# A change to a kernel

A Trainium2 kernel in Tile. Each change is traced through the code before it is run; then its result is given, and at the end why.

## The inputs

The reference program's inputs, by name, type and shape:

~~~text
x: float32 [1, 256, 256, 128]
L0_conv_ln_scale: float32 [128]
L0_conv_ln_bias: float32 [128]
L0_conv_Wq: float32 [128, 128]
L0_conv_Wk: float32 [128, 128]
L0_conv_Wv: float32 [128, 128]
L0_conv_Wb: float32 [128, 4]
L0_conv_Wg: float32 [128, 128]
L0_conv_Wo: float32 [128, 128]
L1_conv_Wf: float32 [128, 128]
L1_conv_bf: float32 [128]
L1_conv_Wi: float32 [128, 128]
L1_conv_bi: float32 [128]
L1_conv_Wd: float32 [128, 128]
L1_conv_bd: float32 [128]
L1_conv_A_real: float32 [64, 7, 7]
L1_conv_A_imag: float32 [64, 7, 7]
L1_conv_B_real: float32 [64, 7, 7]
L1_conv_B_imag: float32 [64, 7, 7]
L2_conv_ln_in_w: float32 [128]
L2_conv_ln_in_b: float32 [128]
L2_conv_p_in_w: float32 [256, 128]
L2_conv_g_in_w: float32 [256, 128]
L2_conv_ln_out_w: float32 [128]
L2_conv_ln_out_b: float32 [128]
L2_conv_p_out_w: float32 [128, 128]
L2_conv_g_out_w: float32 [128, 128]
L3_conv_kernel: float32 [3, 3, 128, 128]
L3_conv_bias: float32 [128]
L3_conv_W: float32 [128, 128]
~~~

## The kernel

This version passes the check below.

~~~python
import math
from contextlib import ExitStack
import numpy as np
import concourse.bass as bass
from concourse import mybir
from concourse._compat import with_exitstack
F32 = mybir.dt.float32
AF = mybir.ActivationFunctionType
ALU = mybir.AluOpType
AX = mybir.AxisListType
PSUM = bass.MemoryType.PSUM
DRAM = bass.MemoryType.DRAM
NOSYNC = mybir.DependencyInfo(mybir.DependencyClass.NoSync, mybir.DependencyReason.DATA)
P = 128
N = 256
NPIX = N * N
NCH = NPIX // 512
NH, HD = 4, 32
KS = 7
HC = P // 2
LN_EPS = 1e-5
LN_EXP = "natural_log_exp_and_others"
EXP_TANH = "exp_and_others"
class Kernel:
    def __init__(self, tc, ins, out):
        self.tc, self.nc, self.out = tc, tc.nc, out
        self.i = ins
        self.last = {}
    def chain(self, key, ins):
        prev = self.last.get(key)
        if prev is not None:
            self.tc.add_manual_dep(ins.ins, prev, NOSYNC, reason=key)
        self.last[key] = ins.ins.name
        return ins
    def act(self, out, in_, func, bias=0.0, scale=1.0, **kw):
        return self.nc.scalar.activation(out, in_, func, bias=bias, scale=scale, **kw)
    def table(self, name, key="table"):
        return self.chain(key, self.nc.scalar.preload_act_table_set(name))
    def mm(self, out, lhsT, rhs, start=True, stop=True):
        return self.nc.tensor.matmul(out, lhsT, rhs, start=start, stop=stop)
    def column(self, pool, src, name):
        t = pool.tile([src.shape[0], 1], F32, name=name)
        self.nc.sync.dma_start(t, src.rearrange("(c o) -> c o", o=1))
        return t
    def load(self, pool, src, name):
        t = pool.tile(list(src.shape), F32, name=name)
        self.nc.sync.dma_start(t, src)
        return t
    def group_affine(self, pool, psum, stats, group, tag):
        nc = self.nc
        mv = pool.tile([P, 2], F32, name=f"mv{tag}")
        nc.vector.bn_aggr(mv, stats)
        pm = psum.tile([P, 2], F32, name=f"pm{tag}", tag="gn")
        self.mm(pm[:, 0:1], group, mv[:, 0:1])
        mg = pool.tile([P, 1], F32, name=f"mg{tag}")
        nc.vector.tensor_copy(mg, pm[:, 0:1])
        d = pool.tile([P, 1], F32, name=f"gd{tag}")
        nc.vector.tensor_sub(d, mv[:, 0:1], mg)
        v = pool.tile([P, 1], F32, name=f"gv{tag}")
        nc.vector.scalar_tensor_tensor(v, d, d, mv[:, 1:2], ALU.mult, ALU.add)
        pv = psum.tile([P, 2], F32, name=f"pv{tag}", tag="gn")
        self.mm(pv[:, 0:1], group, v)
        sd = pool.tile([P, 1], F32, name=f"sd{tag}")
        self.chain("table", self.act(sd, pv[:, 0:1], AF.Sqrt, bias=self.eps))
        ab = pool.tile([P, 2], F32, name=f"ab{tag}")
        nc.vector.reciprocal(ab[:, 0:1], sd)
        nc.vector.scalar_tensor_tensor(ab[:, 1:2], mg, -1.0, ab[:, 0:1], ALU.mult, ALU.mult)
        return ab
    def centering(self, pool, psum, ab, tag):
        lc = pool.tile([P, P], F32, name=f"lc{tag}")
        self.nc.vector.tensor_scalar_mul(lc, self.cmat, ab[:, 0:1])
        pc = psum.tile([P, 2], F32, name=f"pc{tag}", tag="gn")
        self.mm(pc[:, 0:1], self.cmat, ab[:, 1:2])
        cb = pool.tile([P, 1], F32, name=f"cb{tag}")
        self.nc.vector.tensor_copy(cb, pc[:, 0:1])
        return lc, cb
    def layer_norm(self, out, src, lc, cb, work, psum, key):
        nc = self.nc
        n = src.shape[-1]
        zc = psum.tile([P, n], F32, name="zc", tag="zc")
        self.mm(zc, lc, src)
        sq = work.tile([P, n], F32, name="sq", tag="sq")
        self.act(sq, zc, AF.Square, bias=cb)
        var = psum.tile([P, n], F32, name="var", tag="var")
        self.mm(var, self.omat, sq)
        rs = work.tile([P, n], F32, name="rs", tag="rs")
        self.chain(key, self.act(rs, var, AF.Ln, bias=self.eps))
        self.chain(key, self.act(rs, rs, AF.Exp, scale=-0.5))
        nc.vector.scalar_tensor_tensor(out, zc, cb, rs, ALU.add, ALU.mult)
    def constants(self, pool):
        nc = self.nc
        self.ident = self.load(pool, self.i["c_ident"], "ident")
        self.cmat = self.load(pool, self.i["c_center"], "cmat")
        self.omat = self.load(pool, self.i["c_mean"], "omat")
        self.g4 = self.load(pool, self.i["c_group4"], "g4")
        self.g8 = self.load(pool, self.i["c_group8"], "g8")
        self.eps = pool.tile([P, 1], F32, name="eps")
        nc.vector.memset(self.eps, LN_EPS)
        self.eps8 = pool.tile([P, 1], F32, name="eps8")
        nc.vector.memset(self.eps8, 1e-8)
        self.zero = pool.tile([P, 1], F32, name="zero")
        nc.vector.memset(self.zero, 0.0)
        self.one = pool.tile([P, 1], F32, name="one")
        nc.vector.memset(self.one, 1.0)
    def transpose_in(self, xT, stats):
        nc, tc = self.nc, self.tc
        x = self.i["x"].rearrange("b h w c -> (b h w) c")
        with ExitStack() as c:
            io = c.enter_context(tc.tile_pool(name="p0", bufs=3))
            ps = c.enter_context(tc.tile_pool(name="p0s", bufs=3, space=PSUM))
            for b in range(NPIX // 1024):
                xin = io.tile([P, 8, P], F32, name="xin")
                nc.sync.dma_start(xin, x[b * 1024:(b + 1) * 1024].rearrange("(p t) c -> p t c", t=8))
                xo = io.tile([P, P, 8], F32, name="xo")
                pt = ps.tile([P, 8, P], F32, name="pt")
                for t in range(8):
                    nc.tensor.transpose(pt[:, t, :], xin[:, t, :], self.ident)
                for h in range(2):
                    o, i = xo[:, :, 4 * h:4 * h + 4], pt[:, 4 * h:4 * h + 4, :].rearrange("c t p -> c p t")
                    if h:
                        nc.scalar.copy(o, i)
                    else:
                        nc.vector.tensor_copy(o, i)
                xf = xo.rearrange("c p t -> c (p t)")
                for h in range(2):
                    nc.vector.bn_stats(stats[:, 2 * b + h, :], xf[:, h * 512:(h + 1) * 512])
                nc.gpsimd.dma_start(xT[:, b * 1024:(b + 1) * 1024], xf)
    def attention(self, xT, x1T, znT, biasD, stats0, stats1):
        nc, tc, I = self.nc, self.tc, self.i
        with ExitStack() as c:
            wp = c.enter_context(tc.tile_pool(name="aw", bufs=1))
            with ExitStack() as c1:
                ps0 = c1.enter_context(tc.tile_pool(name="awp", bufs=2, space=PSUM))
                ab = self.group_affine(wp, ps0, stats0, self.g4, "0")
                lc, cb = self.centering(wp, ps0, ab, "0")
                lns = self.column(wp, I["L0_conv_ln_scale"], "lns")
                lnb = self.column(wp, I["L0_conv_ln_bias"], "lnb")
                w, wb, raws = {}, {}, {}
                self.lnb = lnb
                for nm, f in (("q", -1.0 / math.sqrt(HD)), ("k", 1.0), ("v", 1.0), ("g", 1.0), ("b", -1.0)):
                    raw = raws[nm] = self.load(wp, I["L0_conv_W" + nm], "raw" + nm)
                    m = raw.shape[1]
                    pb = ps0.tile([P, 2], F32, name="pb" + nm, tag="gn")
                    self.mm(pb[:m, 0:1], raw, lnb)
                    wb[nm] = wp.tile([m, 1], F32, name="wb" + nm)
                    nc.vector.tensor_scalar_mul(wb[nm], pb[:m, 0:1], 0.5 if nm == "g" else f)
                    w[nm] = wp.tile([P, m], F32, name="w" + nm)
                    nc.vector.tensor_scalar(w[nm], raw, lns, f, ALU.mult, ALU.mult)
                wb["gn"] = wp.tile([P, 1], F32, name="wbgn")
                nc.vector.tensor_scalar_mul(wb["gn"], wb["g"], -2.0)
                vbl = wp.tile([P, P], F32, name="vbl")
                nc.vector.tensor_copy(vbl, lnb.to_broadcast([P, P]))
                pvb = ps0.tile([P, P], F32, name="pvb")
                self.mm(pvb, vbl, raws["v"])
                vb = wp.tile([P, P], F32, name="vb")
                nc.vector.tensor_copy(vb, pvb)
                wo = {"f": self.load(wp, I["L0_conv_Wo"], "wo"), "h": wp.tile([P, P], F32, name="woh")}
                nc.vector.tensor_scalar_mul(wo["h"], wo["f"], 0.5)
            with ExitStack() as c1:
                io = c1.enter_context(tc.tile_pool(name="a1", bufs=3))
                work = c1.enter_context(tc.tile_pool(name="a1w", bufs=3))
                ps = c1.enter_context(tc.tile_pool(name="a1s", bufs=2, space=PSUM))
                self.table(LN_EXP)
                for b in range(NPIX // 1024):
                    xin = io.tile([P, 1024], F32, name="xin")
                    nc.sync.dma_start(xin, xT[:, b * 1024:(b + 1) * 1024])
                    zn = io.tile([P, 1024], F32, name="zn")
                    bi = io.tile([NH, 1024], F32, name="bi")
                    for h in range(2):
                        s = slice(h * 512, (h + 1) * 512)
                        self.layer_norm(zn[:, s], xin[:, s], lc, cb, work, ps, "table")
                        pb = ps.tile([NH, 512], F32, name="pbias")
                        self.mm(pb, w["b"], zn[:, s])
                        nc.vector.tensor_scalar_add(bi[:, s], pb, wb["b"])
                    nc.gpsimd.dma_start(znT[:, b * 1024:(b + 1) * 1024], zn)
                    nc.gpsimd.dma_start(biasD[:, b * 1024:(b + 1) * 1024], bi)
            flag = self.bounded(wp, raws, w, wb)
            self.last = {}
            with tc.If(flag > 0) as small:
                self.attend_bounded(xT, x1T, znT, biasD, w, wb, vb, wo, stats1)
            self.last = {}
            with small.Else():
                self.attend_any(xT, x1T, znT, biasD, w, wb, wo, stats1)
            self.last = {}
    def bounded(self, wp, raws, w, wb):
        nc, tc = self.nc, self.tc
        V = nc.vector
        with ExitStack() as c:
            sp = c.enter_context(tc.tile_pool(name="bd", bufs=1))
            ps = c.enter_context(tc.tile_pool(name="bdp", bufs=1, space=PSUM))
            m32 = self.load(sp, self.i["c_block32"], "m32")
            wide = sp.tile([P, P], F32, name="wide")
            V.tensor_copy(wide.rearrange("c (h d) -> c h d", h=NH), w["b"].unsqueeze(2).to_broadcast([P, NH, HD]))
            bcol = {}
            sums = sp.tile([P, 8], F32, name="sums")
            junk = sp.tile([P, P], F32, name="junk")
            gram = {}
            for nm, t in (("q", w["q"]), ("k", w["k"]), ("g", w["g"]), ("b", wide)):
                pg = ps.tile([P, P], F32, name="gram" + nm)
                self.mm(pg, t, t)
                gram[nm] = sp.tile([P, P], F32, name="gr" + nm)
                V.tensor_copy(gram[nm], pg)
            V.tensor_tensor(junk, gram["q"], gram["k"], ALU.mult)
            V.tensor_tensor(junk, junk, m32, ALU.mult)
            V.tensor_reduce(sums[:, 0:1], junk, AX.X, ALU.add)
            for n, nm in ((1, "q"), (2, "k"), (5, "g"), (6, "b")):
                j2 = sp.tile([P, P], F32, name="j" + nm)
                V.tensor_tensor(j2, gram[nm], self.ident, ALU.mult)
                V.tensor_reduce(sums[:, n:n + 1], j2, AX.X, ALU.add)
            V.tensor_tensor(sums[:, 3:4], wb["q"], wb["q"], ALU.mult)
            V.tensor_tensor(sums[:, 4:5], wb["k"], wb["k"], ALU.mult)
            pb = ps.tile([P, 2], F32, name="pbw")
            rawb = sp.tile([P, P], F32, name="rawb")
            V.tensor_copy(rawb.rearrange("c (h d) -> c h d", h=NH), raws["b"].unsqueeze(2).to_broadcast([P, NH, HD]))
            self.mm(pb[:, 0:1], rawb, self.lnb)
            cst = sp.tile([P, 2], F32, name="cst")
            V.tensor_copy(cst[:, 0:1], pb[:, 0:1])
            V.tensor_copy(cst[:, 1:2], wb["g"])
            c2 = sp.tile([P, 2], F32, name="c2")
            V.tensor_tensor(c2, cst, cst, ALU.mult)
            ph = ps.tile([P, 5], F32, name="phs")
            self.mm(ph, m32, sums[:, 0:5])
            hs = sp.tile([P, 5], F32, name="hs5")
            V.tensor_copy(hs, ph)
            t = sp.tile([P, 8], F32, name="terms")
            V.tensor_scalar_mul(t[:, 0:1], hs[:, 0:1], float(P * P))
            V.tensor_tensor(t[:, 1:2], hs[:, 1:2], hs[:, 4:5], ALU.mult)
            V.tensor_tensor(t[:, 2:3], hs[:, 2:3], hs[:, 3:4], ALU.mult)
            V.tensor_scalar_mul(t[:, 1:3], t[:, 1:3], float(P))
            V.tensor_tensor(t[:, 3:4], hs[:, 3:4], hs[:, 4:5], ALU.mult)
            V.tensor_scalar_mul(t[:, 4:6], sums[:, 5:7], float(P))
            V.tensor_copy(t[:, 6:8], c2)
            self.chain("table", self.act(t, t, AF.Sqrt))
            tot = sp.tile([P, 1], F32, name="tot")
            V.tensor_reduce(tot, t, AX.X, ALU.add)
            pt = ps.tile([1, P], F32, name="ptot")
            nc.tensor.transpose(pt, tot, self.ident)
            top = sp.tile([1, 2], F32, name="top")
            V.tensor_reduce(top[:, 0:1], pt, AX.X, ALU.max)
            V.tensor_scalar(top[:, 1:2], top[:, 0:1], 30.0, 0.0, ALU.is_lt, ALU.add)
            fl = wp.tile([1, 1], mybir.dt.int32, name="flag")
            V.tensor_copy(fl, top[:, 1:2])
            return nc.values_load(fl[0:1, 0:1])
    def attend_bounded(self, xT, x1T, znT, biasD, w, wb, vb, wo, stats1):
        nc, tc = self.nc, self.tc
        V = nc.vector
        with ExitStack() as c:
            cp = c.enter_context(tc.tile_pool(name="f0", bufs=1))
            tab = nc.scalar.preload_act_table_set(LN_EXP)
            def act(*a, **k):
                ins = self.act(*a, **k)
                tc.add_manual_dep(ins.ins, tab.ins.name, NOSYNC, reason="table")
                return ins
            ones = cp.tile([P, HD], F32, name="ones")
            V.memset(ones, 1.0)
            bT = cp.tile([P, NH, 2, N], F32, name="bT")
            with ExitStack() as c1:
                bp = c1.enter_context(tc.tile_pool(name="f1", bufs=1))
                ps = c1.enter_context(tc.tile_pool(name="f1s", bufs=2, space=PSUM))
                bias = bp.tile([P, 2, NH, N], F32, name="bias")
                for jc in range(2):
                    nc.sync.dma_start(bias[:, jc], biasD.rearrange("h (j k) -> j h k", k=N)[jc * P:(jc + 1) * P])
                for h in range(NH):
                    pt = ps.tile([P, 2, 2, P], F32, name="pbt")
                    for kc in range(2):
                        for jc in range(2):
                            nc.tensor.transpose(pt[:, kc, jc, :], bias[:, jc, h, kc * P:(kc + 1) * P], self.ident)
                    V.tensor_copy(bT[:, h].rearrange("p k j -> p (k j)"), pt.rearrange("p k a j -> p (k a j)"))
            io = c.enter_context(tc.tile_pool(name="f2", bufs=2))
            pj = c.enter_context(tc.tile_pool(name="f3", bufs=3))
            hp = c.enter_context(tc.tile_pool(name="f4", bufs=2))
            ps = c.enter_context(tc.tile_pool(name="f5", bufs=2, space=PSUM))
            loaded, t, e, nd, dn, og, x1s = {}, {}, {}, {}, {}, {}, {}
            def chunk(rp):
                m = rp // 2
                if m not in loaded:
                    cols = slice(m * 1024, m * 1024 + 1024)
                    zn = io.tile([P, 1024], F32, name="zn2")
                    nc.sync.dma_start(zn, znT[:, cols])
                    xr = io.tile([P, 1024], F32, name="xr", bufs=3)
                    nc.sync.dma_start(xr, xT[:, cols])
                    loaded[m] = zn, xr
                s = slice((rp % 2) * 512, (rp % 2) * 512 + 512)
                return tuple(x[:, s] for x in loaded[m])
            def project(rp, nm):
                if rp >= N // 2:
                    return
                z = chunk(rp)[0]
                o = pj.tile([P, 4, P] if nm == "v" else [P, 512], F32, name="t" + nm)
                if nm == "v":
                    pv = ps.tile([P, 4, P], F32, name="ppv", tag="pj")
                    for ch in range(4):
                        self.mm(pv[:, ch, :], z[:, ch * P:(ch + 1) * P], w["v"])
                    V.tensor_tensor(o, pv, vb.unsqueeze(1).to_broadcast([P, 4, P]), ALU.add)
                else:
                    pp = ps.tile([P, 512], F32, name="pp" + nm, tag="pj")
                    self.mm(pp, w[nm], z)
                    if nm == "g":
                        act(o, pp, AF.Exp, bias=wb["gn"], scale=-1.0)
                    else:
                        self.act(o, pp, AF.Identity, bias=wb[nm])
                t[rp, nm] = o
            def score(i, p2):
                if i >= N:
                    return
                q, k, r = t[i // 2, "q"], t[i // 2, "k"], i % 2
                sc = ps.tile([P, 2, 2, N], F32, name="sc", tag="sc")
                for kc in range(2):
                    for hh in range(2):
                        hs = slice((2 * p2 + hh) * HD, (2 * p2 + hh + 1) * HD)
                        self.mm(sc[:, hh, kc, :], k[hs, r * N + kc * P:r * N + (kc + 1) * P], q[hs, r * N:(r + 1) * N])
                x = hp.tile([P, 2, 2, N], F32, name="e", bufs=7)
                V.tensor_tensor(x, sc, bT[:, 2 * p2:2 * p2 + 2], ALU.add)
                act(x, x, AF.Exp, scale=-1.0)
                e[i, p2] = x
            def values(i):
                v, r = t[i // 2, "v"], i % 2
                nd[i] = ps.tile([P, 2, N], F32, name="nd", tag="nd")
                for n in range(2):
                    for kc in range(2):
                        for h in range(NH):
                            hs = slice(h * HD, (h + 1) * HD)
                            lhs = ones if n else v[:, 2 * r + kc, hs]
                            self.mm(nd[i][hs, n, :], lhs, e[i, h // 2][:, h % 2, kc, :], start=kc == 0, stop=kc == 1)
                d = dn[i] = hp.tile([P, N], F32, name="dn")
                V.scalar_tensor_tensor(d, t[i // 2, "g"][:, r * N:(r + 1) * N], 1.0, nd[i][:, 1, :], ALU.add, ALU.mult)
                act(d, d, AF.Ln)
                act(d, d, AF.Exp, scale=-1.0)
            def divide(i):
                if i < 0:
                    return
                if i % 2 == 0:
                    og[i // 2] = pj.tile([P, 512], F32, name="og")
                rows = slice((i % 2) * N, (i % 2 + 1) * N)
                V.tensor_tensor(og[i // 2][:, rows], nd[i][:, 0, :], dn[i], ALU.mult)
            def output(rp):
                if rp < 0:
                    return
                xr = chunk(rp)[1]
                if rp % 2 == 0:
                    x1s[rp // 2] = io.tile([P, 1024], F32, name="x1")
                x1 = x1s[rp // 2]
                s = slice((rp % 2) * 512, (rp % 2) * 512 + 512)
                px = ps.tile([P, 512], F32, name="px", tag="pj")
                self.mm(px, wo["f"], og[rp])
                V.tensor_tensor(x1[:, s], px, xr, ALU.add)
                V.bn_stats(stats1[:, rp, :], x1[:, s])
                if rp % 2 == 1:
                    nc.gpsimd.dma_start(x1T[:, (rp - 1) * 512:(rp + 1) * 512], x1)
            for rp in range(2):
                for nm in "qkgv":
                    project(rp, nm)
            for i in range(2):
                for p2 in range(2):
                    score(i, p2)
            for i in range(N):
                score(i + 2, 0)
                divide(i - 1)
                project(i // 2 + 2, "g" if i % 2 else "q")
                score(i + 2, 1)
                project(i // 2 + 2, "v" if i % 2 else "k")
                values(i)
                if i % 2 == 0:
                    output(i // 2 - 1)
            divide(N - 1)
            output(N // 2 - 1)
    def attend_any(self, xT, x1T, znT, biasD, w, wb, wo, stats1):
        nc, tc = self.nc, self.tc
        with ExitStack() as c:
            cp = c.enter_context(tc.tile_pool(name="g0", bufs=1))
            bias = cp.tile([P, 2, NH, N], F32, name="bias")
            for jc in range(2):
                nc.sync.dma_start(bias[:, jc], biasD.rearrange("h (j k) -> j h k", k=N)[jc * P:(jc + 1) * P])
            io = c.enter_context(tc.tile_pool(name="a2", bufs=2))
            pj = c.enter_context(tc.tile_pool(name="a2w", bufs=2))
            hp = c.enter_context(tc.tile_pool(name="a2h", bufs=4))
            ps = c.enter_context(tc.tile_pool(name="a2s", bufs=2, space=PSUM))
            with tc.For_i(0, N // 2) as rp:
                zn = io.tile([P, 512], F32, name="zn2")
                nc.sync.dma_start(zn, znT[:, bass.ds(rp * 512, 512)])
                xr = io.tile([P, 512], F32, name="xr")
                nc.sync.dma_start(xr, xT[:, bass.ds(rp * 512, 512)])
                x1 = io.tile([P, 512], F32, name="x1")
                self.attend(rp, zn, xr, x1, w, wb, wo["h"], bias, pj, hp, ps, stats1)
                nc.sync.dma_start(x1T[:, bass.ds(rp * 512, 512)], x1)
    def attend(self, rp, zn, xr, x1, w, wb, wo, bias, pj, hp, ps, stats1):
        nc = self.nc
        z = zn
        proj = {}
        for nm in ("q", "k", "g"):
            pp = ps.tile([P, 512], F32, name="pp" + nm, tag="pj")
            self.mm(pp, w[nm], z)
            t = pj.tile([P, 512], F32, name="t" + nm)
            if nm == "q":
                self.act(t, pp, AF.Identity, bias=wb["q"])
            elif nm == "k":
                nc.vector.tensor_scalar_add(t, pp, wb["k"])
            else:
                self.act(t, pp, AF.Tanh, bias=wb["g"], scale=0.5)
                nc.vector.tensor_scalar_add(t, t, 1.0)
            proj[nm] = t
        pv = ps.tile([P, 4, P], F32, name="ppv", tag="pj")
        for ch in range(4):
            self.mm(pv[:, ch, :], z[:, ch * P:(ch + 1) * P], w["v"])
        v = pj.tile([P, 4, P], F32, name="tv")
        nc.scalar.copy(v, pv)
        q, k = proj["q"], proj["k"]
        po = ps.tile([P, 2, N], F32, name="po", tag="po", bufs=1)
        for r in range(2):
            for h in range(NH):
                hs = slice(h * HD, (h + 1) * HD)
                sc = ps.tile([P, 2, N], F32, name="sc", tag="sc", bufs=3)
                for jc in range(2):
                    c0 = r * N + jc * P
                    self.mm(sc[:, jc, :], q[hs, c0:c0 + P], k[hs, r * N:(r + 1) * N])
                st = hp.tile([P, 2, N], F32, name="st")
                nc.vector.tensor_tensor(st, sc, bias[:, :, h, :], ALU.add)
                nm = hp.tile([P, 2], F32, name="nm")
                nc.vector.tensor_reduce(nm, st, AX.X, ALU.min)
                su = hp.tile([P, 2], F32, name="su")
                for jc in range(2):
                    self.act(st[:, jc, :], st[:, jc, :], AF.Exp, bias=nm[:, jc:jc + 1], scale=-1.0,
                             accum_out=su[:, jc:jc + 1])
                nc.vector.reciprocal(su, su)
                dg = hp.tile([P, 2, P], F32, name="dg")
                for jc in range(2):
                    nc.vector.tensor_scalar_mul(dg[:, jc, :], self.ident, su[:, jc:jc + 1])
                pe = ps.tile([P, 2, N], F32, name="pe", tag="pe")
                for kc in range(2):
                    for jc in range(2):
                        self.mm(pe[:, kc, jc * P:(jc + 1) * P], st[:, jc, kc * P:(kc + 1) * P], dg[:, jc, :])
                at = hp.tile([P, 2, N], F32, name="at")
                if h % 2:
                    nc.scalar.copy(at, pe)
                else:
                    nc.vector.tensor_copy(at, pe)
                for kc in range(2):
                    self.mm(po[hs, r, :], v[:, 2 * r + kc, hs], at[:, kc, :], start=kc == 0, stop=kc == 1)
        og = pj.tile([P, 512], F32, name="og")
        nc.vector.scalar_tensor_tensor(og, po.rearrange("c r j -> c (r j)"), wb["v"], proj["g"], ALU.add, ALU.mult)
        px = ps.tile([P, 512], F32, name="px", tag="pj")
        self.mm(px, wo, og)
        nc.vector.tensor_tensor(x1, px, xr, ALU.add)
        nc.vector.bn_stats(stats1[:, bass.ds(rp, 1), :].rearrange("p a b -> p (a b)"), x1)
    def spectra(self, HD_, name):
        nc, tc, I = self.nc, self.tc, self.i
        with ExitStack() as c:
            sp = c.enter_context(tc.tile_pool(name=name, bufs=1))
            ps = c.enter_context(tc.tile_pool(name=name + "s", bufs=2, space=PSUM))
            tu = self.load(sp, I["c_rows"], "tu")
            H = sp.tile([46, N, HC], F32, name="H")
            for n, (re, im) in enumerate((("A_real", "A_imag"), ("B_real", "B_imag"))):
                kr, ki = (I["L1_conv_" + x].rearrange("c p q -> p c q") for x in (re, im))
                ka = sp.tile([3 * KS, HC, 2 * KS], F32, name=f"ka{n}")
                nc.vector.memset(ka, 0.0)
                for p0, q0, src in ((0, 0, kr), (0, KS, ki), (KS, 0, ki), (2 * KS, KS, kr)):
                    nc.sync.dma_start(ka[p0:p0 + KS, :, q0:q0 + KS], src)
                o = 32 * n
                for c0 in range(0, HC, 4):
                    ph = ps.tile([P, 4, N], F32, name="ph", tag=f"ph{n}")
                    for cc in range(4):
                        self.mm(ph[o:o + 2 * KS, cc, :], ka[:, c0 + cc, :], tu)
                    dst = H[o:o + 2 * KS, :, c0:c0 + 4].rearrange("q u c -> q c u")
                    if n:
                        nc.scalar.copy(dst, ph[o:o + 2 * KS])
                    else:
                        nc.vector.tensor_copy(dst, ph[o:o + 2 * KS])
                nc.sync.dma_start(HD_[n], H[o:o + 2 * KS])
    def recurrence(self, x1T, x2T, HD_, stats1, statsR, statsI):
        nc, tc, I = self.nc, self.tc, self.i
        with ExitStack() as c:
            wp = c.enter_context(tc.tile_pool(name="rw", bufs=1))
            ev = wp.tile([46, 2 * N], F32, name="ev")
            for o in (0, 32):
                nc.sync.dma_start(ev[o:o + 2 * KS], I["c_cols"])
            gw, gb = {}, {}
            with tc.tile_pool(name="rwp", bufs=2, space=PSUM) as ps0:
                ab = self.group_affine(wp, ps0, stats1, self.g4, "1")
                abc = wp.tile([P, 2, 2], F32, name="abc")
                for half in range(2):
                    for ri in range(2):
                        nc.sync.dma_start(abc[half * HC:(half + 1) * HC, ri, :], ab[ri * HC:(ri + 1) * HC, :])
                for g, f, add in (("f", 0.5, 2.0), ("i", 0.5, 0.0), ("d", 1.0, 0.0)):
                    raw = self.load(wp, I["L1_conv_W" + g], "rw" + g)
                    bv = I["L1_conv_b" + g].rearrange("(r c) -> c r", c=HC)
                    b0 = wp.tile([P, 2], F32, name="rb" + g)
                    pb = ps0.tile([P, 2], F32, name="rpb" + g, tag="gn")
                    for half in range(2):
                        hs = slice(half * HC, (half + 1) * HC)
                        with nc.allow_non_contiguous_dma("a bias vector"):
                            nc.sync.dma_start(b0[hs, :], bv)
                        for ri in range(2):
                            self.mm(pb[hs, ri:ri + 1], raw[:, ri * HC:(ri + 1) * HC], ab[:, 1:2])
                    gb[g] = wp.tile([P, 2], F32, name="gb" + g)
                    nc.vector.scalar_tensor_tensor(gb[g], b0, add, pb, ALU.add, ALU.add)
                    if f != 1.0:
                        nc.vector.tensor_scalar_mul(gb[g], gb[g], f)
                    gw[g] = wp.tile([P, P], F32, name="gw" + g)
                    nc.vector.tensor_scalar_mul(gw[g], raw, ab[:, 0:1])
            io = c.enter_context(tc.tile_pool(name="r1", bufs=2))
            tp = c.enter_context(tc.tile_pool(name="r1t", bufs=1))
            ps = c.enter_context(tc.tile_pool(name="r1s", bufs=4, space=PSUM))
            for b in range(N // 4):
                self.recur(b, x1T, x2T, HD_, ev, gw, gb, abc, io, tp, ps, statsR, statsI)
    def recur(self, b, x1T, x2T, HD_, ev, gw, gb, abc, io, tp, ps, statsR, statsI):
        nc = self.nc
        V = nc.vector
        wide = lambda n: tp.tile([P, 2, 512], F32, name=n, tag="w", bufs=24)
        thin = lambda n: tp.tile([P, 512], F32, name=n, tag="s", bufs=26)
        both = lambda t: t.unsqueeze(1).to_broadcast([P, 2, 512])
        split = lambda t: t.rearrange("p (r v) -> p r v", v=N)
        MUL, ADD, SUB = ALU.mult, ALU.add, ALU.subtract
        def tt(out, a, b_, op):
            V.tensor_tensor(out, a, b_, op)
            return out
        def stt(out, a, s, b_, op0, op1):
            V.scalar_tensor_tensor(out, a, s, b_, op0, op1)
            return out
        def square(name, a):
            t = thin(name)
            self.act(t, a, AF.Square)
            return t
        xf = io.tile([P, 1024], F32, name="xf")
        nc.sync.dma_start(xf, x1T[:, b * 1024:(b + 1) * 1024])
        xc = io.tile([P, 2, 512], F32, name="xc")
        hs_ = io.tile([46, 2, 2, HC], F32, name="hs")
        for half in range(2):
            src = x1T[:, b * 1024 + half * 512:b * 1024 + (half + 1) * 512]
            nc.sync.dma_start(xc[half * HC:(half + 1) * HC], src.rearrange("(r c) n -> c r n", c=HC))
        for n in range(2):
            for half in range(2):
                r0 = b * 4 + half * 2
                nc.sync.dma_start(hs_[32 * n:32 * n + 2 * KS, :, half, :], HD_[n, :, r0:r0 + 2, :])
        def gate(g):
            z = ps.tile([P, 2, 512], F32, name="z" + g, tag="z")
            for ri in range(2):
                for half in range(2):
                    self.mm(z[half * HC:(half + 1) * HC, ri, :], gw[g][:, ri * HC:(ri + 1) * HC],
                            xf[:, half * 512:(half + 1) * 512])
            return z
        def spectrum(n):
            z = ps.tile([P, 2, 2, N], F32, name=f"sp{n}", tag="z")
            o = slice(32 * n, 32 * n + 2 * KS)
            for r in range(2):
                self.mm(z[:, r].rearrange("p i v -> p (i v)"), hs_[o, r].rearrange("q h c -> q (h c)"), ev[o])
            return z
        za = spectrum(0)
        a2 = wide("a2")
        self.act(a2.rearrange("p i (r v) -> p r i v", v=N), za, AF.Square)
        m2 = tt(thin("m2"), a2[:, 0], a2[:, 1], ADD)
        zd = gate("d")
        ab_, sp = wide("absz"), wide("relu")
        for ri in range(2):
            self.act(ab_[:, ri], zd[:, ri], AF.Abs, bias=gb["d"][:, ri:ri + 1])
            self.act(sp[:, ri], zd[:, ri], AF.Relu, bias=gb["d"][:, ri:ri + 1])
        self.table(LN_EXP)
        ch = lambda ins: self.chain("table", ins)
        ch(self.act(ab_, ab_, AF.Exp, scale=-1.0))
        ch(self.act(ab_, ab_, AF.Ln, bias=self.one))
        mag, inv = thin("mag"), thin("inv")
        ch(self.act(mag, m2, AF.Ln, bias=self.eps8))
        ch(self.act(mag, mag, AF.Exp, scale=0.5))
        ch(self.act(inv, mag, AF.Ln, bias=self.eps8))
        ch(self.act(inv, inv, AF.Exp, scale=-1.0))
        self.table(EXP_TANH)
        ch(self.act(mag, mag, AF.Tanh, scale=0.5))
        th = {}
        for g in ("f", "i"):
            z = gate(g)
            th[g] = wide("th" + g)
            for ri in range(2):
                ch(self.act(th[g][:, ri], z[:, ri], AF.Tanh, bias=gb[g][:, ri:ri + 1], scale=0.5))
        zb = spectrum(1)
        stt(inv, mag, 1.0, inv, ADD, MUL)
        A = wide("A")
        for ri in range(2):
            stt(split(A[:, ri]), za[:, :, ri, :], 0.475, split(inv), MUL, MUL)
        a2 = wide("A2")
        self.act(a2, A, AF.Square)
        f = th["f"]
        V.tensor_scalar(f, f, 0.5, 0.5, MUL, ADD)
        t = tt(thin("t"), f[:, 0], f[:, 1], ADD)
        tt(t, t, A[:, 0], MUL)
        d = tt(thin("d"), a2[:, 0], a2[:, 1], ADD)
        tt(d, d, f[:, 0], MUL)
        tt(d, d, f[:, 1], MUL)
        al = be = None
        u, w, tr, dn = t, d, t, d
        for n in (2, 4, 8):
            t2 = square(f"tq{n}", tr)
            tr2 = stt(thin(f"tr{n}"), dn, -2.0, t2, MUL, ADD)
            dn2 = square(f"dn{n}", dn)
            if n == 2:
                tr, dn = tr2, dn2
                q = tt(thin("q4"), tr, d, ADD)
                be = stt(thin("be4"), t, 1.0, q, ADD, ADD)
                w = tt(thin("w4"), q, d, MUL)
                u = tt(thin("u4"), tr, t, MUL)
            else:
                tr, dn = tr2, dn2
                g = stt(thin(f"g{n}"), tr, 1.0, w, ADD, ADD)
                tt(g, g, be, MUL)
                tt(al, al, u, MUL)
                be = tt(g, g, al, ADD)
                w = tt(thin(f"w{2 * n}"), w, tr, MUL)
                tt(w, w, dn, ADD)
                if n < 8:
                    u = tt(thin(f"u{2 * n}"), u, tr, MUL)
            al = tt(thin(f"al{2 * n}"), be, d, MUL)
            stt(al, w, 1.0, al, ADD, SUB)
        xn = wide("xn")
        for ri in range(2):
            self.act(xn[:, ri], xc[:, ri], AF.Identity, bias=abc[:, ri, 1:2], scale=abc[:, ri, 0:1])
        p0, p1 = wide("p0"), wide("p1")
        for ri in range(2):
            for p_, i in ((p0, 0), (p1, 1)):
                tt(split(p_[:, ri]), zb[:, :, ri, :], split(xn[:, i]), MUL)
        v = wide("v")
        tt(v[:, 0], p0[:, 0], p1[:, 1], SUB)
        tt(v[:, 1], p1[:, 0], p0[:, 1], ADD)
        tt(sp, sp, ab_, ADD)
        stt(sp, th["i"], 1.0, sp, ADD, MUL)
        stt(v, v, 0.05, sp, MUL, MUL)
        p0, p1 = wide("y0"), wide("y1")
        tt(p0, A, both(v[:, 0]), MUL)
        tt(p1, A, both(v[:, 1]), MUL)
        y = wide("y")
        tt(y[:, 0], p0[:, 0], p1[:, 1], SUB)
        tt(y[:, 1], p1[:, 0], p0[:, 1], ADD)
        tt(y, y, f, MUL)
        tt(y, y, both(be), MUL)
        tt(v, v, both(al), MUL)
        tt(v, v, y, ADD)
        x2 = io.tile([P, 2, 512], F32, name="x2")
        tt(x2, v, xc, ADD)
        V.bn_stats(statsR[:, b, :], x2[:, 0])
        V.bn_stats(statsI[:, b, :], x2[:, 1])
        for half in range(2):
            dst = x2T[:, b * 1024 + half * 512:b * 1024 + (half + 1) * 512]
            nc.gpsimd.dma_start(dst.rearrange("(r c) n -> c r n", c=HC), x2[half * HC:(half + 1) * HC])
    def triangle(self, x2T, x3T, leftD, rightD, gateD, prodD, statsR, statsI, stats3):
        nc, tc, I = self.nc, self.tc, self.i
        with ExitStack() as c:
            wp = c.enter_context(tc.tile_pool(name="tw", bufs=1))
            w, wb = {}, {}
            with tc.tile_pool(name="twp", bufs=2, space=PSUM) as ps0:
                abR = self.group_affine(wp, ps0, statsR, self.g8, "2r")
                abI = self.group_affine(wp, ps0, statsI, self.g8, "2i")
                ab = wp.tile([P, 2], F32, name="ab2")
                nc.vector.tensor_copy(ab[:HC], abR[:HC])
                nc.vector.tensor_copy(ab[HC:], abI[HC:])
                lc, cb = self.centering(wp, ps0, ab, "2")
                lnw = self.column(wp, I["L2_conv_ln_in_w"], "ln2w")
                lnb = self.column(wp, I["L2_conv_ln_in_b"], "ln2b")
                low = self.column(wp, I["L2_conv_ln_out_w"], "lnow")
                lob = self.column(wp, I["L2_conv_ln_out_b"], "lnob")
                raw = {"p": self.load(wp, I["L2_p_in"], "praw"), "g": self.load(wp, I["L2_g_in"], "graw"),
                       "o": self.load(wp, I["L2_p_out"], "oraw"), "e": self.load(wp, I["L2_g_out"], "eraw")}
                for nm, m, c0, sc, bb, f in (("pl", "p", 0, lnw, lnb, 1.0), ("pr", "p", P, lnw, lnb, 1.0),
                                             ("gl", "g", 0, lnw, lnb, 0.5), ("gr", "g", P, lnw, lnb, 0.5),
                                             ("e", "e", 0, lnw, lnb, 0.5), ("o", "o", 0, low, lob, 0.5)):
                    rw = raw[m][:, c0:c0 + P]
                    pb = ps0.tile([P, 2], F32, name="tpb" + nm, tag="gn")
                    self.mm(pb[:, 0:1], rw, bb)
                    wb[nm] = wp.tile([P, 1], F32, name="twb" + nm)
                    nc.vector.tensor_scalar_mul(wb[nm], pb[:, 0:1], f)
                    w[nm] = wp.tile([P, P], F32, name="tw" + nm)
                    nc.vector.tensor_scalar_mul(w[nm], rw, sc)
            with ExitStack() as c1:
                io = c1.enter_context(tc.tile_pool(name="t1", bufs=2))
                work = c1.enter_context(tc.tile_pool(name="t1w", bufs=3))
                ps = c1.enter_context(tc.tile_pool(name="t1s", bufs=2, space=PSUM))
                for b in range(NPIX // 1024):
                    cols = slice(b * 1024, (b + 1) * 1024)
                    xin = io.tile([P, 1024], F32, name="xin")
                    nc.sync.dma_start(xin, x2T[:, cols])
                    zn = work.tile([P, 1024], F32, name="zn")
                    outs = {nm: io.tile([P, 1024], F32, name="t" + nm) for nm in ("l", "r", "e")}
                    self.table(LN_EXP)
                    for h in range(2):
                        s = slice(h * 512, (h + 1) * 512)
                        self.layer_norm(zn[:, s], xin[:, s], lc, cb, work, ps, "table")
                    self.table(EXP_TANH)
                    for h in range(2):
                        s = slice(h * 512, (h + 1) * 512)
                        for nm in ("l", "r"):
                            pg = ps.tile([P, 512], F32, name="pg", tag="pg")
                            self.mm(pg, w["g" + nm], zn[:, s])
                            sg = work.tile([P, 512], F32, name="sg")
                            self.chain("table", self.act(sg, pg, AF.Tanh, bias=wb["g" + nm], scale=0.5))
                            nc.vector.tensor_scalar(sg, sg, 0.5, 0.5, ALU.mult, ALU.add)
                            pp = ps.tile([P, 512], F32, name="pp", tag="pp")
                            self.mm(pp, w["p" + nm], zn[:, s])
                            nc.vector.scalar_tensor_tensor(outs[nm][:, s], pp, wb["p" + nm], sg, ALU.add, ALU.mult)
                        pg = ps.tile([P, 512], F32, name="pge", tag="pg")
                        self.mm(pg, w["e"], zn[:, s])
                        self.chain("table", self.act(outs["e"][:, s], pg, AF.Tanh, bias=wb["e"], scale=0.5))
                    for nm, dst in (("l", leftD), ("r", rightD), ("e", gateD)):
                        nc.gpsimd.dma_start(dst[:, cols], outs[nm])
            with ExitStack() as c1:
                io = c1.enter_context(tc.tile_pool(name="t2", bufs=3))
                ps = c1.enter_context(tc.tile_pool(name="t2s", bufs=2, space=PSUM))
                for d in range(P):
                    lr = io.tile([P, 2, 2, N], F32, name="lr")
                    rk = []
                    for n, src in enumerate((leftD, rightD)):
                        nc.sync.dma_start(lr[:, n], src[d].rearrange("(p a k) -> p a k", p=P, a=2))
                        pt = ps.tile([P, 2, 2, P], F32, name=f"pt{n}", tag=f"pt{n}")
                        for a in range(2):
                            for kc in range(2):
                                nc.tensor.transpose(pt[:, kc, a, :], lr[:, n, a, kc * P:(kc + 1) * P], self.ident)
                        t = io.tile([P, 2, 2, P] if n == 0 else [P, 2, P, 2], F32, name=f"k{n}")
                        if n == 0:
                            nc.scalar.copy(t, pt)
                        else:
                            for kc in range(2):
                                nc.vector.tensor_copy(t[:, kc], pt[:, kc].rearrange("k a p -> k p a"))
                        rk.append(t)
                    po = ps.tile([P, 2, N], F32, name="po")
                    for a in range(2):
                        for kc in range(2):
                            self.mm(po[:, a, :], rk[0][:, kc, a, :], rk[1][:, kc].rearrange("k p a -> k (p a)"),
                                    start=kc == 0, stop=kc == 1)
                    o = io.tile([P, 2, N], F32, name="o")
                    self.act(o, po, AF.Copy, scale=1.0 / N)
                    nc.gpsimd.dma_start(prodD[d].rearrange("(p a j) -> p a j", p=P, a=2), o)
            with ExitStack() as c1:
                io = c1.enter_context(tc.tile_pool(name="t3", bufs=3))
                work = c1.enter_context(tc.tile_pool(name="t3w", bufs=3))
                ps = c1.enter_context(tc.tile_pool(name="t3s", bufs=2, space=PSUM))
                self.table(LN_EXP)
                for b in range(NPIX // 1024):
                    cols = slice(b * 1024, (b + 1) * 1024)
                    pr, ga, xin = (io.tile([P, 1024], F32, name=n) for n in ("pr", "ga", "xin"))
                    nc.sync.dma_start(pr, prodD[:, cols])
                    nc.sync.dma_start(ga, gateD[:, cols])
                    nc.sync.dma_start(xin, x2T[:, cols])
                    x3 = io.tile([P, 1024], F32, name="x3")
                    for h in range(2):
                        s = slice(h * 512, (h + 1) * 512)
                        on = work.tile([P, 512], F32, name="on")
                        self.layer_norm(on, pr[:, s], self.cmat, self.zero, work, ps, "table")
                        py = ps.tile([P, 512], F32, name="py")
                        self.mm(py, w["o"], on)
                        y = work.tile([P, 512], F32, name="y")
                        self.act(y, py, AF.Identity, bias=wb["o"], scale=0.5)
                        nc.vector.scalar_tensor_tensor(y, ga[:, s], 1.0, y, ALU.add, ALU.mult)
                        nc.vector.tensor_tensor(x3[:, s], y, xin[:, s], ALU.add)
                        nc.vector.bn_stats(stats3[:, 2 * b + h, :], x3[:, s])
                    nc.gpsimd.dma_start(x3T[:, cols], x3)
    def convolution(self, x3T, stats3):
        nc, tc, I = self.nc, self.tc, self.i
        out = self.out.rearrange("b h w c -> (b h w) c")
        ROWS = 16
        with ExitStack() as c:
            wp = c.enter_context(tc.tile_pool(name="cw", bufs=1))
            kw = wp.tile([P, 9, P], F32, name="kw")
            bw = wp.tile([P, 1], F32, name="bw")
            with tc.tile_pool(name="cwp", bufs=2, space=PSUM) as ps0:
                ab = self.group_affine(wp, ps0, stats3, self.g4, "3")
                wd = self.load(wp, I["L3_conv_W"], "wd")
                kt = self.load(wp, I["L3_kernel"], "kt")
                bv = self.column(wp, I["L3_conv_bias"], "bv")
                pb = ps0.tile([P, 2], F32, name="cpb", tag="gn")
                self.mm(pb[:, 0:1], wd, bv)
                nc.vector.tensor_copy(bw, pb[:, 0:1])
                for t in range(9):
                    pk = ps0.tile([P, P], F32, name="cpk")
                    self.mm(pk, kt[:, t, :], wd)
                    nc.vector.tensor_copy(kw[:, t, :], pk)
            io = c.enter_context(tc.tile_pool(name="c1", bufs=2))
            ps = c.enter_context(tc.tile_pool(name="c1s", bufs=2, space=PSUM))
            for blk in range(N // ROWS):
                r0 = blk * ROWS
                lo, hi = max(r0 - 1, 0), min(r0 + ROWS + 1, N)
                xr = io.tile([P, ROWS + 2, N], F32, name="xr")
                xp = io.tile([P, ROWS + 2, N + 2], F32, name="xp")
                s0, s1 = lo - (r0 - 1), hi - (r0 - 1)
                nc.sync.dma_start(xr[:, s0:s1, :], x3T[:, lo * N:hi * N].rearrange("c (r w) -> c r w", w=N))
                nc.vector.memset(xp[:, :, 0:1], 0.0)
                nc.vector.memset(xp[:, :, N + 1:N + 2], 0.0)
                if s0:
                    nc.vector.memset(xp[:, 0, :], 0.0)
                if s1 < ROWS + 2:
                    nc.vector.memset(xp[:, ROWS + 1, :], 0.0)
                for s in range(s0, s1, 6):
                    e = min(s + 6, s1)
                    nc.vector.tensor_scalar(xp[:, s:e, 1:N + 1], xr[:, s:e, :], ab[:, 0:1], ab[:, 1:2], ALU.mult, ALU.add)
                for r in range(0, ROWS, 2):
                    pc = ps.tile([P, 2, N], F32, name="pc")
                    for t in range(9):
                        dy, dx = divmod(t, 3)
                        self.mm(pc, kw[:, t, :], xp[:, r + dy:r + dy + 2, dx:dx + N], start=t == 0, stop=t == 8)
                    y = io.tile([P, 512], F32, name="y")
                    nc.vector.scalar_tensor_tensor(y, pc.rearrange("c r w -> c (r w)"), bw,
                                                   xr[:, r + 1:r + 3, :].rearrange("c r w -> c (r w)"), ALU.add, ALU.add)
                    pt = ps.tile([P, 4, P], F32, name="pt")
                    yt = y.rearrange("c (p t) -> c t p", t=4)
                    for t in range(4):
                        nc.tensor.transpose(pt[:, t, :], yt[:, t, :], self.ident)
                    o = io.tile([P, 4, P], F32, name="o")
                    nc.scalar.copy(o, pt)
                    p0 = (r0 + r) * N
                    nc.gpsimd.dma_start(out[p0:p0 + 512].rearrange("(p t) c -> p t c", t=4), o)
    def run(self, ctx):
        nc, tc = self.nc, self.tc
        const = ctx.enter_context(tc.tile_pool(name="const", bufs=1))
        dram = ctx.enter_context(tc.tile_pool(name="dram", bufs=1, space=DRAM))
        image = lambda n: dram.tile([P, NPIX], F32, name=n)
        self.constants(const)
        stats = {n: const.tile([P, NCH if n in "013" else NCH // 2, 6], F32, name="stats" + n) for n in ("0", "1", "R", "I", "3")}
        xT, x1T, x2T, x3T, znT = (image(n) for n in ("xT", "x1T", "x2T", "x3T", "znT"))
        biasD = dram.tile([NH, NPIX], F32, name="biasD")
        HD_ = dram.tile([2, 2 * KS, N, HC], F32, name="HD")
        leftD, rightD, gateD, prodD = (image(n) for n in ("leftD", "rightD", "gateD", "prodD"))
        self.transpose_in(xT, stats["0"])
        self.spectra(HD_, "sp")
        self.attention(xT, x1T, znT, biasD, stats["0"], stats["1"])
        self.recurrence(x1T, x2T, HD_, stats["1"], stats["R"], stats["I"])
        self.triangle(x2T, x3T, leftD, rightD, gateD, prodD, stats["R"], stats["I"], stats["3"])
        self.convolution(x3T, stats["3"])
@with_exitstack
def tile_kernel(ctx: ExitStack, tc, ins, out):
    Kernel(tc, ins, out).run(ctx)
def constants():
    f = np.float32
    eye = np.eye(P)
    c = np.arange(P)
    g4 = (c[:, None] // 4 == c[None, :] // 4) / 4.0
    h = c % HC
    g8 = (h[:, None] // 4 == h[None, :] // 4) / 8.0
    ang = 2 * np.pi * ((np.arange(KS)[:, None] + (N - KS) // 2) * np.arange(N)[None, :] % N) / N
    co, si = np.cos(ang), np.sin(ang)
    rows = np.concatenate([co, si, -si], 0)
    cols = np.concatenate([np.concatenate([co, -si], 1), np.concatenate([si, co], 1)], 0)
    a = {"c_ident": eye, "c_center": eye - 1.0 / P, "c_mean": np.full((P, P), 1.0 / P), "c_group4": g4,
         "c_group8": g8, "c_rows": rows, "c_cols": cols,
         "c_block32": c[:, None] // HD == c[None, :] // HD}
    return {k: np.ascontiguousarray(v.astype(f)) for k, v in a.items()}
_RENAMED = {"L2_conv_p_in_w": "L2_p_in", "L2_conv_g_in_w": "L2_g_in", "L2_conv_p_out_w": "L2_p_out",
            "L2_conv_g_out_w": "L2_g_out", "L3_conv_kernel": "L3_kernel"}
def arrays_of(inputs):
    arrays = constants()
    for name, a in inputs.items():
        a = np.asarray(a)
        if name in _RENAMED:
            if name == "L3_conv_kernel":
                a = a.reshape(9, P, P).transpose(2, 0, 1)
            else:
                a = a.T
            name = _RENAMED[name]
        arrays[name] = np.ascontiguousarray(a)
    return arrays
def kernel(**inputs):
    import concourse.bacc as bacc
    import concourse.tile as tile
    from concourse.bass_utils import run_bass_kernel_spmd
    nc = bacc.Bacc("TRN2", target_bir_lowering=False, num_devices=1)
    arrays = arrays_of(inputs)
    aps = {n: nc.dram_tensor(f"in_{n}_dram", a.shape, mybir.dt.from_np(a.dtype), kind="ExternalInput").ap()
           for n, a in arrays.items()}
    out = nc.dram_tensor("out_0_dram", (1, N, N, P), F32, kind="ExternalOutput").ap()
    with tile.TileContext(nc) as tc:
        tile_kernel(tc, aps, out)
    r = run_bass_kernel_spmd(nc, [{f"in_{n}_dram": a for n, a in arrays.items()}], core_ids=[0])
    return r.results[0]["out_0_dram"]
~~~

## The check

Each version is built for the chip and then run in the instruction-level simulator with its race detector on. The run must end, and the outputs must be finite and agree with the reference within bounds. A version can fail by a data race, a semaphore race, a deadlock, NaN or inf, wrong values, a read of memory that it has not written, or a refusal by the build. The simulator fills memory that was never written with NaN and refuses most reads of bytes that still belong to an earlier tile. Tile gives a tile its slot at its first write; tiles of one tag take their slots in the order in which the code first writes them, while other ready work may be reordered; a deadlock over slots is found when the kernel is built. The race detector takes semaphore waits and drains, with what follows from them, as order. Queue order serves between TensorE's matmuls and transposes, except in the row-tile case below; on another engine it does not order a compute instruction's write after an earlier compute instruction's read, whatever the distance. It also counts as data races, when nothing orders them, two engines on one PSUM bank and 32-partition quadrant, reads included; two matmuls from different row tiles of one tiling mode into one bank and quadrant; and two Pool instructions in which different Q7 cores both read or both write the same 16 partitions, the cores being counted from each operand's start partition. A wait on an engine's compute instruction covers its earlier compute instructions. Most reads of SBUF or PSUM bytes last written under another tensor's name are refused, padding included.

## Change 1, to the kernel above

~~~diff
--- before.py
+++ after.py
@@ -253,7 +253,7 @@
                 return ins
             ones = cp.tile([P, HD], F32, name="ones")
             V.memset(ones, 1.0)
-            bT = cp.tile([P, NH, 2, N], F32, name="bT")
+            bT = cp.tile([P, 2, NH, N], F32, name="bT")
             with ExitStack() as c1:
                 bp = c1.enter_context(tc.tile_pool(name="f1", bufs=1))
                 ps = c1.enter_context(tc.tile_pool(name="f1s", bufs=2, space=PSUM))
@@ -265,7 +265,7 @@
                     for kc in range(2):
                         for jc in range(2):
                             nc.tensor.transpose(pt[:, kc, jc, :], bias[:, jc, h, kc * P:(kc + 1) * P], self.ident)
-                    V.tensor_copy(bT[:, h].rearrange("p k j -> p (k j)"), pt.rearrange("p k a j -> p (k a j)"))
+                    V.tensor_copy(bT[:, :, h], pt.rearrange("p k a j -> p k (a j)"))
             io = c.enter_context(tc.tile_pool(name="f2", bufs=2))
             pj = c.enter_context(tc.tile_pool(name="f3", bufs=3))
             hp = c.enter_context(tc.tile_pool(name="f4", bufs=2))
@@ -300,19 +300,19 @@
                     else:
                         self.act(o, pp, AF.Identity, bias=wb[nm])
                 t[rp, nm] = o
-            def score(i, p2):
+            def score(i):
                 if i >= N:
                     return
                 q, k, r = t[i // 2, "q"], t[i // 2, "k"], i % 2
-                sc = ps.tile([P, 2, 2, N], F32, name="sc", tag="sc")
                 for kc in range(2):
-                    for hh in range(2):
-                        hs = slice((2 * p2 + hh) * HD, (2 * p2 + hh + 1) * HD)
-                        self.mm(sc[:, hh, kc, :], k[hs, r * N + kc * P:r * N + (kc + 1) * P], q[hs, r * N:(r + 1) * N])
-                x = hp.tile([P, 2, 2, N], F32, name="e", bufs=7)
-                V.tensor_tensor(x, sc, bT[:, 2 * p2:2 * p2 + 2], ALU.add)
-                act(x, x, AF.Exp, scale=-1.0)
-                e[i, p2] = x
+                    sc = ps.tile([P, NH, N], F32, name="sc", tag="sc")
+                    for h in range(NH):
+                        hs = slice(h * HD, (h + 1) * HD)
+                        self.mm(sc[:, h, :], k[hs, r * N + kc * P:r * N + (kc + 1) * P], q[hs, r * N:(r + 1) * N])
+                    x = hp.tile([P, NH, N], F32, name="e", bufs=7)
+                    V.tensor_tensor(x, sc, bT[:, kc], ALU.add)
+                    act(x, x, AF.Exp, scale=-1.0)
+                    e[i, kc] = x
             def values(i):
                 v, r = t[i // 2, "v"], i % 2
                 nd[i] = ps.tile([P, 2, N], F32, name="nd", tag="nd")
@@ -321,7 +321,7 @@
                         for h in range(NH):
                             hs = slice(h * HD, (h + 1) * HD)
                             lhs = ones if n else v[:, 2 * r + kc, hs]
-                            self.mm(nd[i][hs, n, :], lhs, e[i, h // 2][:, h % 2, kc, :], start=kc == 0, stop=kc == 1)
+                            self.mm(nd[i][hs, n, :], lhs, e[i, kc][:, h, :], start=kc == 0, stop=kc == 1)
                 d = dn[i] = hp.tile([P, N], F32, name="dn")
                 V.scalar_tensor_tensor(d, t[i // 2, "g"][:, r * N:(r + 1) * N], 1.0, nd[i][:, 1, :], ALU.add, ALU.mult)
                 act(d, d, AF.Ln)
@@ -350,18 +350,16 @@
             for rp in range(2):
                 for nm in "qkgv":
                     project(rp, nm)
-            for i in range(2):
-                for p2 in range(2):
-                    score(i, p2)
+            score(0)
+            score(1)
             for i in range(N):
-                score(i + 2, 0)
+                score(i + 2)
                 divide(i - 1)
-                project(i // 2 + 2, "g" if i % 2 else "q")
-                score(i + 2, 1)
-                project(i // 2 + 2, "v" if i % 2 else "k")
+                for nm in "gv" if i % 2 else "qk":
+                    project(i // 2 + 2, nm)
+                if i % 2 == 1:
+                    output(i // 2 - 1)
                 values(i)
-                if i % 2 == 0:
-                    output(i // 2 - 1)
             divide(N - 1)
             output(N // 2 - 1)
     def attend_any(self, xT, x1T, znT, biasD, w, wb, wo, stats1):
~~~

### Trace

1. The diff, hunk by hunk.
- `bT` goes from `[P, NH, 2, N]` to `[P, 2, NH, N]`: SBUF pool `f0`, same bytes.
- The copy out of `pt` now writes `bT[:, :, h]` and reads `pt` as `p k (a j)`.
- `score(i)` loses `p2`: one `sc` tile `[P, NH, N]` (tag `sc`, pool `f5`) per `kc`, four matmuls over `h`, one add with `bT[:, kc]`, one Exp, stored as `e[i, kc]` (tag `e`, `bufs=7`).
- `values` reads `e[i, kc][:, h, :]` as the moving operand.
- The main loop calls `score(i + 2)` once, groups the projections, and moves `output(i // 2 - 1)` to odd `i`, ahead of `values(i)`. Tags `pj`, `og`, `xr`, `x1` are touched.

2. Is `bT` filled as it is read? `pt[:, kc, jc, :]` holds the transpose of `bias[:, jc, h, kc*P:(kc+1)*P]`: partition is the key within chunk `kc`, columns are the query within chunk `jc`. The view `p k (a j)` is `[128, 2, 256]`, and `bT[:, :, h]` is `[128, 2, 256]` with a step of 1024 elements on `kc`. So `bT[p, kc, h, j]` is the bias of head `h`, query `j`, key `kc*128+p`. The four trips of `h` write all of it, on VectorE, PSUM to SBUF. `bT[:, kc]` is `[128, 4, 256]`, the shape of `sc`. Layout and coverage agree.

3. Are the values the same? `sc[:, h, :]` is `k[hs, r*256+kc*128 : +128].T @ q[hs, r*256 : +256]`, a `[128, 256]` output with K = 32. `values` pairs `v[:, 2*r+kc, hs]` with `e[i, kc][:, h, :]`: the same key chunk and the same head. The flags `start=kc == 0, stop=kc == 1` and the loop order in `values` are unchanged, and each `h` writes its own quadrant of `nd`. Each `sc` matmul has start and stop set, so a later one clears bits in the bank but leaves the earlier head's data, and nothing accumulates. The arithmetic holds.

4. Does PSUM fit? `sc` is 4 × 256 × 4 = 4096 bytes per partition, two banks, as before. With `bufs=2`: `sc` 4 banks, `pj` 2 banks, `nd` (2048 bytes) 2 banks, 8 of 8. SBUF `e` stays at 4096 bytes × 7. No space refusal.

5. Which row tile writes which bank? The operands start at partition `h * 32`. The Trainium skill, page "TensorE: Matmul & The Clock Gate", states that the row of the tile position follows the partition at which `lhsT` and `rhs` start, and that such K = 32 matmuls run concurrently. So `h` = 0, 1, 2, 3 are row tiles 0, 32, 64, 96. M = 128, so every output covers all four quadrants.
- Before: `sc[:, hh, kc, :]` started at byte `hh*2048 + kc*1024`. The first bank took only head `2*p2`, the second only head `2*p2+1`. One row tile per bank within a tile.
- After: `sc[:, h, :]` starts at byte `h*1024`. Head 0 covers bytes 0–1023, head 1 1024–2047, both in the first bank; heads 2 and 3 cover 2048–4095, both in the second bank.

6. Does anything order head 0 against head 1? For `score(0)`, `kc = 0`, TensorE gets four matmuls in a row: `h=0` (rows 0–31, first bank), `h=1` (rows 32–63, first bank), `h=2` (rows 64–95, second bank), `h=3` (rows 96–127, second bank). They share `q`, `k` and the `sc` slot, so whatever the first waits for, the second needs nothing more. The lines hold no `add_manual_dep` and no other engine's instruction between them; the first reader, `V.tensor_tensor(x, sc, bT[:, kc], ALU.add)`, follows all four. Two TensorE writes in one tile get queue order only, and the check does not accept queue order across row tiles. The Trainium skill, page "PSUM — Partial Sum Buffer", states that different row tiles must not access one bank at the same time, that software has to separate them, and that a different address in the same bank and quadrant still collides. All four matmuls have the same tiling mode (K = 32, M = 128). This is the counted case: two row tiles into one bank and quadrant. It recurs at `kc = 1`, at `score(1)`, at a middle row such as 130 and at row 255.

7. Is this branch run? `attend_bounded` sits under `tc.If(flag > 0)`, where `flag` is 1 if the bound `top[:, 0:1]` is below 30. The input values are not printed. The name `small` and the pipelined, unrolled form mark it as the main path; if `attend_any` ran instead, the changed code would only be built. This stays as the main doubt.

8. Do the `e` slots cycle? Before the loop four `e` tiles are written (rows 0, 1). Trip 0 adds two for row 2: six live. `values(0)` frees two. Trip 1 writes the seventh and eighth tiles; the eighth needs the slot of `e[0, 0]`, whose last reader is in `values(0)`, earlier in the code. At `i = 254, 255` `score` returns at once. At most six are live against seven slots.

9. Do the projection slots cycle? `tq`, `tk`, `tg`, `tv` have three slots each. At `i = 2`, `project(3, "q")` needs the slot of `t[0, "q"]`, last read by `score(1)` in the prologue. At `i = 3`, `project(3, "g")` and `"v"` need the slots of pair 0, last read in `values(1)`. Both readers come earlier in the code. For `nd` (two slots), `values(i)` needs the slot of `nd[i-2]`, released by `divide(i-2)` in trip `i-1`.

10. Does the moved `output` find its data and a slot? At `i = 1` it returns (`rp = -1`). At `i = 3`, `output(0)` reads `og[0]`, written by `divide(0)` in trip 1 and `divide(1)` in trip 2. At `i = 255` it handles `rp = 126`; the tail call handles 127 after `divide(255)`. Every `rp` from 0 to 127 is covered once, in order, so `x1` and `stats1` are complete. `og` has three slots: `og[1]` is first written in trip 3 by `divide(2)`, so two are live. `xr` has three: chunk 3 loads at `i = 8` (`project(6)`) and needs chunk 0's slot, last read by `output(1)` at `i = 5`. `px` takes a `pj` slot after `ppg` and `ppv`, whose readers depend on nothing later. No cycle forms.

11. Weighing. Shapes, space, values and slots close in steps 2–4 and 8–10. One fault remains: heads 0 and 1, and heads 2 and 3, write one bank from different row tiles with only queue order between them. It does not depend on the schedule and should be met at the first `score(0)`, provided the bounded branch is taken. The forecast is a data race, a PSUM bank conflict on `sc`.

Verdict before the run: it fails with a data race (chance of passing: 6 in 100).

### Result

The version failed with a data race.

~~~text
PsumBankConflict: PSUM bank conflict (core 0): PE WRITE(sc_3736) and the earlier PE WRITE(sc_3736) both use PSUM bank 2, partitions 0-31, and nothing orders them: the earlier instruction is PE instruction #1071 and engine PE is only synchronized with PE instructions through #1065. PSUM collision: two Tensor Engine matmuls from different row tiles (stationary operands at SBUF partitions 0 and 32, tiling mode 32x128) write the same PSUM bank quadrant (partitions 0-127 and 0-127) without ordering. The PE array runs different row tiles of one tiling mode concurrently; on trn2 this is NRT error 1004 (PSUM_COLLISION) at 4 or more fp32 columns per matmul and silently wrong sums at 1-2 columns.
Prior Instruction I-3737 :  PE Matmult out=[dt.float32@sc_3736_set:[[1024, 128], [1, 256]]] in=[dt.float32@tq_3698_set:[[512, 32], [1, 256]], dt.float32@tk_3702_set:[[512, 32], [1, 128]]] start_tensor_calc=True stop_tensor_calc=True tile_size=(32, 128) tile_position=(0, 0) 
Current Instruction I-3738 :  PE Matmult out=[dt.float32@sc_3736_set+256:[[1024, 128], [1, 256]]] in=[dt.float32@tq_3698_set+16384:[[512, 32], [1, 256]], dt.float32@tk_3702_set+16384:[[512, 32], [1, 128]]] start_tensor_calc=True stop_tensor_calc=True tile_size=(32, 128) tile_position=(32, 0) 
~~~

## Trying a fix

Steps 5 and 6 found this: I-3737 is head 0 (row tile 0, offset 0), I-3738 is head 1 (row tile 32, offset 256), both in bank 2 of sc_3736. Each head needs its own bank; pairing both kc halves of a head there fits four banks if sc has one slot.

~~~diff
--- before.py
+++ after.py
@@ -305,11 +305,11 @@
                     return
                 q, k, r = t[i // 2, "q"], t[i // 2, "k"], i % 2
+                sc = ps.tile([P, NH, 2, N], F32, name="sc", tag="sc", bufs=1)
                 for kc in range(2):
-                    sc = ps.tile([P, NH, N], F32, name="sc", tag="sc")
                     for h in range(NH):
                         hs = slice(h * HD, (h + 1) * HD)
-                        self.mm(sc[:, h, :], k[hs, r * N + kc * P:r * N + (kc + 1) * P], q[hs, r * N:(r + 1) * N])
+                        self.mm(sc[:, h, kc, :], k[hs, r * N + kc * P:r * N + (kc + 1) * P], q[hs, r * N:(r + 1) * N])
                     x = hp.tile([P, NH, N], F32, name="e", bufs=7)
-                    V.tensor_tensor(x, sc, bT[:, kc], ALU.add)
+                    V.tensor_tensor(x, sc[:, :, kc, :], bT[:, kc], ALU.add)
                     act(x, x, AF.Exp, scale=-1.0)
                     e[i, kc] = x
~~~

Head h now starts at byte 2048*h, so each bank of sc sees one row tile. PSUM stays at 4 + 2 + 2 = 8 banks. Matmuls of kc = 1 share banks with the VectorE add of kc = 0, but Tile orders two engines on one bank of a tile. The single slot is freed by the second add, which waits for nothing later in the code. The remaining risk is a fault in the reordered loop that the first one hid; none shows in the recount. Chance of passing: 90 in 100.

The patched version passed the check.

The run confirms that the layout with one head per bank passes, along with the change's loop order; the patched version was not run on a chip. The patch cures the fault. It gives up the second `sc` slot: the `kc = 1` matmuls wait for the add of `kc = 0`, and the next `score` waits for the last add. The per-`kc` `e` tiles and the regrouped loop stay. The code shows no other place to mend.

## Why change 1 failed

The rule, from the message and from the Trainium skill, page "PSUM — Partial Sum Buffer": different row tiles of one tiling mode must not write one bank and quadrant unordered. In the original kernel `sc[:, hh, kc, :]` began at element `hh*512 + kc*256`, so each bank of a tile held one head, and a later tile took the slot after the VectorE add had read it.

A chip would be harmed (not run): that page reports status 1004 at four or more fp32 columns per matmul, and these have 256.

The trace in hindsight. The forecast was right, by the real cause. Steps 5 and 6 decided it.

Step 8's "At most six are live" holds in code order, where `values(0)` comes before `score(3)`. It is no bound on the schedule: row 3's first tile needs no `e` slot released, so seven can be live if `score(3)` is moved ahead of `values(0)`. No cycle follows: as the step found, the eighth tile's slot is freed by a reader that comes earlier in the code.

Step 7 rested on unprinted inputs and a guess from the name `small`; the message names `sc`, `tq` and `tk` with a 256-column moving `tq`, which fits `attend_bounded`, so that branch ran. The pair is likely from the first `score(0)`. Change 1 itself was not run past the conflict; the patched version keeps its `e` tiles, projections and moved `output`, and its pass bears out steps 8 to 10 for those lines.

To carry over. When a change alters where matmuls with fewer than 128 contraction rows, whose operands start at different partitions, write in PSUM, compute each output's offset against the 512 fp32 values of a bank and check that no bank and 32-partition quadrant is written by two row tiles of one tiling mode without a wait between them.
